# Stack of attention variants, expert layers and quantized LoRA blocks over batches

A Trainium2 kernel in raw Bass, and a series of changes to it. Each change is traced through the code, then its result is given.

The kernel runs `PASSES` = 8 passes, each over two sequences of 256 tokens held as [128, 512] tiles in `x`, `z`, `xn` and `y`. A pass goes through causal, multi-query, linear and arccos attention, two expert stages, an MLP and three LoRA blocks, with normalisations before the stages and inside each block. PE does the matmuls into the PSUM tensor `ps`, ScalarE the table functions, VectorE the elementwise work and residual sums, GpSimd the initial memsets of `v9`, `v33`, `negm` and `z`, and SP the DMA traffic. Each engine except GpSimd runs its own `Fori`, and explicit semaphores order them. The class `Signal` turns a pass index and a stage name into the count to wait for, so `resid` counts one increment for the first memset of `x` and one per write named in `RESID`, while `xin_loaded` and `out_stored` count 16 for each input load and output store, and `out_stored` 16 more for the memset of `z`.

## The inputs

The reference program's inputs, by name, type and shape:

~~~text
L0_attn_x: float32 [16, 256, 128]
L0_attn_WQ: float32 [128, 128]
L0_attn_WK: float32 [128, 128]
L0_attn_WV: float32 [128, 128]
L0_attn_WO: float32 [128, 128]
L0_ffn_Wr: float32 [128, 8]
L0_ffn_br: float32 [8]
L0_ffn_W1: float32 [8, 128, 512]
L0_ffn_b1: float32 [8, 512]
L0_ffn_W2: float32 [8, 512, 128]
L0_ffn_b2: float32 [8, 128]
L1_attn_Wq: float32 [128, 128]
L1_attn_Wk: float32 [128, 128]
L1_attn_Wv: float32 [128, 128]
L1_attn_Wo: float32 [128, 128]
L1_ffn_g1: float32 [128]
L1_ffn_g2: float32 [128]
L1_ffn_Wq: float32 [128, 128]
L1_ffn_Wkc: float32 [32, 128]
L1_ffn_Wvc: float32 [32, 128]
L1_ffn_Wo: float32 [128, 128]
L1_ffn_Wr: float32 [8, 128]
L1_ffn_expert_bias: float32 [8]
L1_ffn_sW1: float32 [128, 128]
L1_ffn_sW2: float32 [128, 128]
L1_ffn_sW3: float32 [128, 128]
L1_ffn_eW1: float32 [8, 128, 128]
L1_ffn_eW2: float32 [8, 128, 128]
L1_ffn_eW3: float32 [8, 128, 128]
L2_attn_wqkv: float32 [128, 384]
L2_attn_wo: float32 [128, 128]
L2_ffn_n1_w: float32 [128]
L2_ffn_qkv_w: float32 [384, 128]
L2_ffn_o_w: float32 [128, 128]
L2_ffn_n2_w: float32 [128]
L2_ffn_gate_w: float32 [8, 128]
L2_ffn_up_w: float32 [512, 128]
L2_ffn_down_w: float32 [128, 512]
L3_attn_w_qkv: float32 [384, 128]
L3_attn_b_qkv: float32 [384]
L3_attn_w_out: float32 [128, 128]
L3_attn_b_out: float32 [128]
L3_ffn_qweights: int32 [6, 128, 128]
L3_ffn_scales: float32 [6, 128, 8]
L3_ffn_biases: float32 [6, 128]
L3_ffn_lora_a: float32 [6, 32, 128]
L3_ffn_lora_b: float32 [6, 128, 32]
L3_ffn_ln_gamma: float32 [3, 128]
L3_ffn_ln_beta: float32 [3, 128]
~~~

## The kernel

This version passes the check below. Parts that the changes do not touch are left out, as marked.

~~~python
from contextlib import ExitStack
import numpy as np
import concourse.bass as bass
from concourse import mybir
ALU = mybir.AluOpType
ACT = mybir.ActivationFunctionType
F32 = mybir.dt.float32
BF16 = mybir.dt.bfloat16
U32 = mybir.dt.uint32
I32 = mybir.dt.int32
AX = mybir.AxisListType
P = 128
BATCH, SEQ = 16, 256
PAIR = 2
TOK = PAIR * SEQ
TILES = TOK // P
PASSES = BATCH // PAIR
HEADS, HD = 16, 8
GROUPS, QUAD = 4, 32
HPG = HEADS // GROUPS
V1 = HD + 1
EXPERTS = 8
FF0 = 512
CH0 = FF0 // P
CAP = max(1, int(SEQ / EXPERTS * 1.25))
MQH, MQD = 4, 32
MV1 = MQD + 1
NEG = -1.0e30
RANK, QGROUP = 32, 16
LIN_EPS = 1e-5
CLIP = float(np.float32(1.0) - np.float32(1e-7))
CLIP_LO = float(np.float32(-1.0) + np.float32(1e-7))
GEO_POWER = -3.2
CONST = [("ident", P), ("blk8", P), ("esel", GROUPS * P), ("keep_kq", 3 * P), ("mean", P), ("aug", 1),
         ("iota", EXPERTS), ("eps5", 1), ("eps6", 1), ("half", 1), ("one", 1), ("ln1024", 1)]
MASKS = [("mask_qk", 2 * P), ("mask_kq", 3 * P), ("before", P), ("ones", P)]
HEADED = [("q", GROUPS * P), ("k", GROUPS * P), ("v", P), ("o", P)]
STAGES = {
    "masks": MASKS,
    "const": CONST,
    "causal0": HEADED,
    "moe0": [("router", EXPERTS), ("rbias", EXPERTS), ("w1", EXPERTS * FF0), ("b1", EXPERTS * CH0),
# ... lines 43 to 45 left out
    "moe1": [("g", 1), ("router", EXPERTS), ("rbias", EXPERTS), ("w1", (EXPERTS + 1) * P), ("w3", (EXPERTS + 1) * P),
             ("w2", (EXPERTS + 1) * P)],
    "linear": HEADED,
    "causal2": [("g", 1)] + HEADED,
    "mlp": [("g", 1), ("router", EXPERTS), ("up", FF0), ("down", FF0)],
    "arccos": [("q", P), ("k", P), ("v", P), ("o", P), ("bq", 1), ("bk", 1), ("bv", P), ("bo", 1)],
    "qlora": [("bias", 6), ("gamma", 3), ("beta", 3), ("scale", 6 * P), ("la", 6 * P), ("lb", 6 * P)],
}
def columns():
    out, at = {}, 0
    for stage, parts in STAGES.items():
        first, names = at, {}
        for name, width in parts:
            names[name] = (at, width)
            at += width
        out[stage] = (first, at, names)
    return out, at
class Signal:
    def __init__(self, sem, counts, ahead=0):
        self.sem, self.base, self.total, self.ahead = sem, {}, 0, ahead
        for stage in sorted(counts, key=ORDER.index):
            self.base[stage] = self.total
            self.total += counts[stage]
    def at(self, it, stage, n=1):
        return it * self.total + (self.ahead + self.base[stage] + n)
ORDER = ["load", "causal0", "moe0", "causal1", "mqa_in", "mqa", "moe1", "linear", "causal2_in", "causal2", "mlp",
         "arccos", "qlora", "block0_in", "block0", "block1_in", "block1", "block2_in", "block2"]
CAUSAL = ("causal0", "causal1", "causal2")
HEADED_STAGES = ("causal0", "causal1", "linear", "causal2")
NORMS = {
    "causal0": ("x", "xn", True, ("resid", "load")),
    "moe0": ("x", "xn", True, ("resid", "causal0")),
    "causal1": ("x", "xn", True, ("resid", "moe0")),
    "mqa_in": ("x", "z", True, ("resid", "causal1")),
    "mqa": ("z", "xn", False, ("norm", "mqa_in")),
    "moe1": ("z", "xn", False, ("resid", "mqa")),
    "linear": ("x", "xn", True, ("resid", "moe1")),
    "causal2_in": ("x", "z", True, ("resid", "linear")),
    "causal2": ("z", "xn", False, ("norm", "causal2_in")),
    "mlp": ("z", "xn", False, ("resid", "causal2")),
    "arccos": ("x", "xn", True, ("resid", "mlp")),
    "qlora": ("x", "z", True, ("resid", "arccos")),
    "block0": ("y", "xn", True, ("resid", "block0_in")),
    "block1": ("y", "xn", True, ("resid", "block1_in")),
    "block2": ("y", "xn", True, ("resid", "block2_in")),
}
RESID = ["load", "causal0", "moe0", "causal1", "mqa", "moe1", "linear", "causal2", "mlp", "arccos",
         "block0_in", "block0", "block1_in", "block1", "block2_in", "block2"]
ESETS = PAIR * GROUPS * 2
MSETS = PAIR * 3
QSETS = PAIR * 2
ASETS = PAIR * 8
ARC_STEPS = 6
def build(nc, x_dram, w_dram, qw_dram, out_dram):
    cols, width = columns()
    with ExitStack() as ctx:
        def sb(name, shape, dt=F32):
            return ctx.enter_context(nc.sbuf_tensor(name, shape, dt))
        def sem(name):
            return ctx.enter_context(nc.semaphore(name))
        def signal(name, counts, ahead=0):
            return Signal(sem(name), counts, ahead)
        skip = cols["masks"][1]
        wts = sb("wts", [P, width - skip])
        weff = sb("weff", [P, 6 * P])
        def W(stage, name):
            at, n = cols[stage][2][name]
            return wts[:, at - skip:at - skip + n]
        def C(name):
            return W("const", name)
        ident_bf = sb("ident_bf", [P, P], BF16)
        mask_qk = sb("mask_qk", [P, 2 * P], BF16)
        mask_kq = sb("mask_kq", [P, 3 * P], BF16)
        before_bf = sb("before_bf", [P, P], BF16)
        ones_bf = sb("ones_bf", [P, P], BF16)
        xin = sb("xin", [P, TOK])
        buf = {n: sb(n, [P, TOK]) for n in ("x", "z", "xn", "y")}
        x, z, xn, y = (buf[n] for n in ("x", "z", "xn", "y"))
        cen = sb("cen", [P, TOK])
        sq = sb("sq", [P, TOK])
# ... lines 126 to 144 left out
        def M(name):
            at, n = cols["masks"][2][name]
            return masks[:, at:at + n]
        lg = sb("lg", [P, TILES, EXPERTS])
        pr = sb("pr", [P, TILES, EXPERTS])
        t8 = sb("t8", [P, TILES, EXPERTS])
        ix = sb("ix", [P, TILES, EXPERTS], U32)
# ... lines 152 to 154 left out
        ohs = sb("ohs", [P, TILES, EXPERTS])
        ohs_bf = sb("ohs_bf", [P, TILES, EXPERTS], BF16)
        wtok = sb("wtok", [P, TILES, EXPERTS])
        s1 = sb("s1", [P, TILES, 1])
        s2 = sb("s2", [P, TILES, 1])
        s3 = sb("s3", [P, TILES, 1])
        s4 = sb("s4", [P, TILES, 1])
        ps = ctx.enter_context(nc.psum_tensor("ps", [P, 8, 512], F32))
        loaded = {s: sem(f"loaded_{s}") for s in STAGES}
        qint_loaded = sem("qint_loaded")
        consts_ready = sem("consts_ready")
        wait_carrier = sem("wait_carrier")
        dequant_step = sem("dequant_step")
        lora_ps = sem("lora_ps")
        weff_ready = sem("weff_ready")
        xin_loaded = sem("xin_loaded")
        out_stored = sem("out_stored")
        LNS = [n for n in NORMS if NORMS[n][2]]
        resid = signal("resid", {r: 1 for r in RESID}, ahead=1)
        norm_mean = signal("norm_mean", {n: 1 for n in LNS})
        norm_cen = signal("norm_cen", {n: 1 for n in LNS})
        norm_sq = signal("norm_sq", {n: 1 for n in NORMS})
        norm_var = signal("norm_var", {n: 1 for n in NORMS})
        norm_ln = signal("norm_ln", {n: 1 for n in NORMS})
        norm_rstd = signal("norm_rstd", {n: 1 for n in NORMS})
        norm_out = signal("norm_out", {n: 1 for n in NORMS})
        qk_ps = signal("qk_ps", {s: 2 * GROUPS for s in HEADED_STAGES} | {"mqa": 2, "arccos": 2 * GROUPS})
        q_ready = signal("q_ready", {s: GROUPS for s in HEADED_STAGES} | {"mqa": 1, "arccos": GROUPS})
        k_ready = signal("k_ready", {s: GROUPS for s in HEADED_STAGES} | {"mqa": 1, "arccos": GROUPS})
        v_ps = signal("v_ps", {s: 1 for s in HEADED_STAGES + ("mqa", "arccos")})
        v_ready = signal("v_ready", {s: 1 for s in HEADED_STAGES + ("mqa", "arccos")})
        max_ps = signal("max_ps", {s: MSETS for s in CAUSAL} | {"mqa": TILES})
        max_done = signal("max_done", {s: MSETS for s in CAUSAL} | {"mqa": TILES})
        negm_ps = signal("negm_ps", {s: 1 for s in CAUSAL + ("mqa",)})
        negm_ready = signal("negm_ready", {s: 1 for s in CAUSAL + ("mqa",)})
        score_ps = signal("score_ps", {s: ESETS for s in HEADED_STAGES} | {"mqa": QSETS, "arccos": ASETS})
        probs_ready = signal("probs_ready", {s: ESETS for s in HEADED_STAGES} | {"mqa": QSETS})
# ... lines 192 to 228 left out
        gelu_ready = signal("gelu_ready", {f"block{i}": 1 for i in range(3)})
        signals = {"resid": resid, "norm": norm_out}
        block = ctx.enter_context(nc.Block())
        def resid_of(stage):
            return z if stage in ("mqa", "causal2") else x
        def norm_pe(pe, it, n):
            src, _, centred, (kind, after) = NORMS[n]
            pe.wait_ge(signals[kind].sem, signals[kind].at(it, after))
            if centred:
                nc.tensor.matmul(ps[:, 0, :], C("mean"), buf[src][:], start=True, stop=True).then_inc(norm_mean.sem, 1)
            pe.wait_ge(norm_sq.sem, norm_sq.at(it, n))
            nc.tensor.matmul(ps[:, 1, :], C("mean"), sq[:], start=True, stop=True).then_inc(norm_var.sem, 1)
# ... lines 241 to 251 left out
        def norm_dve(dve, it, n, gain=None):
            src, dst, centred, (kind, after) = NORMS[n]
            if centred:
                dve.wait_ge(signals[kind].sem, signals[kind].at(it, after))
                dve.wait_ge(norm_mean.sem, norm_mean.at(it, n))
                nc.vector.tensor_tensor(cen[:], buf[src][:], ps[:, 0, :], ALU.subtract).then_inc(norm_cen.sem, 1)
            dve.wait_ge(norm_rstd.sem, norm_rstd.at(it, n))
            if centred:
                nc.vector.tensor_tensor(buf[dst][:], cen[:], rstd[:], ALU.mult).then_inc(norm_out.sem, 1)
            else:
                nc.vector.scalar_tensor_tensor(out=buf[dst][:], in0=buf[src][:], scalar=gain, in1=rstd[:],
                                               op0=ALU.mult, op1=ALU.mult).then_inc(norm_out.sem, 1)
        def rows(j, n):
            return slice(QUAD * j, QUAD * j + n)
        def eset(e):
            return e // (2 * GROUPS), e // 2 % GROUPS, e % 2
        def headed_project_pe(pe, it, s):
            pe.wait_ge(loaded[s], 16)
            pe.wait_ge(norm_out.sem, norm_out.at(it, s))
            for i, w in enumerate(("q", "k")):
                for g in range(GROUPS):
                    nc.tensor.matmul(ps[:, GROUPS * i + g, :], W(s, w)[:, g * P:(g + 1) * P], xn[:],
                                     start=True, stop=True).then_inc(qk_ps.sem, 1)
            pe.wait_ge(q_ready.sem, q_ready.at(it, s, 1))
            values_pe(s, xn, W(s, "v"), P)
        def values_pe(s, src, w, n):
            for t in range(TILES):
                last = nc.tensor.matmul(ps[:, 0, t * n:(t + 1) * n], src[:, t * P:(t + 1) * P], w,
                                        start=True, stop=True)
            last.then_inc(v_ps.sem, 1)
# ... lines 282 to 292 left out
        def headed_project_dve(dve, it, s):
            for g in range(GROUPS):
                dve.wait_ge(qk_ps.sem, qk_ps.at(it, s, GROUPS + g + 1))
                if s == "linear":
                    nc.vector.tensor_scalar(k4[:, g, :], ps[:, GROUPS + g, :], 0.0, None, ALU.max)\
                        .then_inc(k_ready.sem, 1)
                else:
                    nc.vector.tensor_scalar(k4[:, g, :], ps[:, GROUPS + g, :], C("aug"), None, ALU.add)\
                        .then_inc(k_ready.sem, 1)
        def qkv_wait_pe(pe, it, s):
            pe.wait_ge(q_ready.sem, q_ready.at(it, s, GROUPS))
            pe.wait_ge(k_ready.sem, k_ready.at(it, s, GROUPS))
            pe.wait_ge(v_ready.sem, v_ready.at(it, s))
        def mset(m):
            b, part = m // 3, m % 3
            return (b, 0, P, 0, GROUPS) if part == 0 else (b, 1, SEQ, 2 * (part - 1), 2)
# ... lines 309 to 381 left out
        def headed_exp_act(act, it, s):
            for e in range(ESETS):
                act.wait_ge(score_ps.sem, score_ps.at(it, s, e + 1))
                if e >= 3:
                    act.wait_ge(pv_ps.sem, pv_ps.at(it, s, e - 2))
                bank = 2 * (e % 3)
                nc.scalar.activation(probs[:, e % 3, :, 0:3 * P], ps[:, bank:bank + 2, 0:3 * P], ACT.Exp)\
                    .then_inc(probs_ready.sem, 1)
# ... lines 390 to 415 left out
        def attn_out_pe(pe, it, s):
            pe.wait_ge(y_ready.sem, y_ready.at(it, s, PAIR))
            for t in range(TILES):
                last = nc.tensor.transpose(ps[:, 0, t * P:(t + 1) * P], ytok[:, t, :], C("ident"))
            last.then_inc(yT_ps.sem, 1)
            pe.wait_ge(yT_ready.sem, yT_ready.at(it, s))
            nc.tensor.matmul(ps[:, 1, :], W(s, "o"), yT[:], start=True, stop=True).then_inc(o_ps.sem, 1)
        def attn_out_act(act, it, s):
            act.wait_ge(yT_ps.sem, yT_ps.at(it, s))
            nc.scalar.activation(yT[:], ps[:, 0, :], ACT.Copy).then_inc(yT_ready.sem, 1)
        def attn_out_dve(dve, it, s):
            dve.wait_ge(o_ps.sem, o_ps.at(it, s))
            r = resid_of(s)
            if s == "arccos":
                nc.vector.scalar_tensor_tensor(out=r[:], in0=ps[:, 1, :], scalar=W(s, "bo"), in1=r[:],
                                               op0=ALU.add, op1=ALU.add).then_inc(resid.sem, 1)
            else:
                nc.vector.tensor_tensor(r[:], r[:], ps[:, 1, :], ALU.add).then_inc(resid.sem, 1)
        def headed_pe(pe, it, s):
            headed_project_pe(pe, it, s)
            qkv_wait_pe(pe, it, s)
            if s in CAUSAL:
                max_pe(pe, it, s)
            headed_scores_pe(pe, it, s)
            attn_out_pe(pe, it, s)
        def headed_act(act, it, s):
            headed_project_act(act, it, s)
            if s in CAUSAL:
                headed_exp_act(act, it, s)
            attn_out_act(act, it, s)
        def headed_dve(dve, it, s):
            headed_project_dve(dve, it, s)
            if s in CAUSAL:
                max_dve(dve, it, s)
                headed_norm_dve(dve, it, s, 0)
            else:
                linear_mask_dve(dve, it, s)
            headed_norm_dve(dve, it, s, 1)
            attn_out_dve(dve, it, s)
        def mqa_pe(pe, it):
            s = "mqa"
            pe.wait_ge(loaded[s], 16)
            pe.wait_ge(norm_out.sem, norm_out.at(it, s))
            nc.tensor.matmul(ps[:, 2, :], W(s, "q"), xn[:], start=True, stop=True).then_inc(qk_ps.sem, 1)
# ... lines 460 to 521 left out
        def mqa_dve(dve, it):
            s = "mqa"
            dve.wait_ge(qk_ps.sem, qk_ps.at(it, s, 2))
            nc.vector.tensor_copy(k4[:, 0, :], ps[:, 3, :]).then_inc(k_ready.sem, 1)
            for m in range(TILES):
                dve.wait_ge(max_ps.sem, max_ps.at(it, s, m + 1))
                base = MQH * (m % 2)
                nc.vector.tensor_reduce(negm[:, m, 0, :].rearrange("p (j r) -> p j r", r=QUAD)[:, :, HD],
                                        ps[:, base:base + MQH, 0:SEQ], AX.X, ALU.max, negate=True)\
                    .then_inc(max_done.sem, 1)
            dve.wait_ge(negm_ps.sem, negm_ps.at(it, s))
            nc.vector.tensor_copy(q4[:, 1, :], ps[:, 0, :]).then_inc(negm_ready.sem, 1)
            for b in range(PAIR):
                dve.wait_ge(pv_ps.sem, pv_ps.at(it, s, 2 * (b + 1)))
                o = ps[:, 6 + b, 0:2 * MQH * MV1].rearrange("p (h d) -> p h d", d=MV1)
                r = rden[:, b, 0:2 * MQH].unsqueeze(2)
                nc.vector.tensor_copy(r, o[:, :, MQD:MV1]).then_inc(den_step.sem, 1)
                dve.wait_ge(den_step.sem, den_step.at(it, s, 2 * b + 1))
                nc.vector.reciprocal(r, r).then_inc(den_step.sem, 1)
                dve.wait_ge(den_step.sem, den_step.at(it, s, 2 * b + 2))
                nc.vector.tensor_tensor(ytok[:, 2 * b:2 * b + 2, :].rearrange("p t (h d) -> p (t h) d", d=MQD),
                                        o[:, :, 0:MQD], r.broadcast_to([P, 2 * MQH, MQD]), ALU.mult)\
                    .then_inc(y_ready.sem, 1)
            attn_out_dve(dve, it, s)
        def aset(a):
            return a // 8, a // 4 % 2, 2 * (a // 2 % 2), a % 2
        def arccos_pe(pe, it):
            s = "arccos"
            pe.wait_ge(loaded[s], 16)
            pe.wait_ge(norm_out.sem, norm_out.at(it, s))
            for i, w in enumerate(("q", "k")):
# ... lines 553 to 625 left out
        def arccos_dve(dve, it):
            s = "arccos"
            dve.wait_ge(v_ps.sem, v_ps.at(it, s))
            nc.vector.tensor_tensor(v9[:, :, :, 0:HD].rearrange("p t h d -> p (t h) d"),
                                    ps[:, 0, :].rearrange("p (h d) -> p h d", d=HD),
                                    W(s, "bv").unsqueeze(1).broadcast_to([P, TILES, P])
                                    .rearrange("p t (h d) -> p t h d", d=HD), ALU.add).then_inc(v_ready.sem, 1)
            for i in range(2):
# ... lines 634 to 636 left out
            for i, raw in enumerate((y, z)):
                dve.wait_ge(arc_rn.sem, arc_rn.at(it, s, i + 1))
                rn = rstd if i == 0 else xn
                nc.vector.tensor_tensor(raw[:], raw[:], rn[:], ALU.mult).then_inc(arc_unit.sem, 1)
            for g in range(GROUPS):
                dve.wait_ge(qk_ps.sem, qk_ps.at(it, s, GROUPS + g + 1))
# ... lines 643 to 650 left out
            for b in range(PAIR):
                for kt in range(2):
# ... lines 653 to 664 left out
                    last = nc.vector.tensor_tensor(vs[:, b, kt, :, :], v9[:, 2 * b + kt, :, :],
                                                   nsum[:, b, kt, :].unsqueeze(2).broadcast_to([P, HEADS, V1]),
                                                   ALU.mult)
                last.then_inc(vs_ready.sem, 1)
            for b in range(PAIR):
                headed_norm_dve(dve, it, s, b)
            attn_out_dve(dve, it, s)
        def router_pe(pe, it, s):
            pe.wait_ge(norm_out.sem, norm_out.at(it, s))
            pe.wait_ge(loaded[s], 16)
            for t in range(TILES):
                last = nc.tensor.matmul(ps[:, 0, t * EXPERTS:(t + 1) * EXPERTS], xn[:, t * P:(t + 1) * P],
# ... lines 677 to 690 left out
            for e in range(n):
                for t in range(TILES):
                    last = nc.tensor.matmul(ps[:, (e if n > 1 else 5), t * P:(t + 1) * P],
                                            wtok[:, t, e:e + 1].broadcast_to([P, P]), C("ident"),
                                            start=True, stop=True)
                if e in (EXPERTS // 2 - 1, n - 1):
                    last.then_inc(wbc_ps.sem, 1)
        def router_act(act, it, s):
            act.wait_ge(route_shift.sem, route_shift.at(it, s))
            nc.scalar.activation(pr[:], lg[:], ACT.Exp).then_inc(route_exp.sem, 1)
            if s == "moe1":
                act.wait_ge(gap_ready.sem, gap_ready.at(it, s))
                nc.scalar.activation(s2[:], s1[:], ACT.Exp).then_inc(gap_exp.sem, 1)
            act.wait_ge(wbc_ps.sem, wbc_ps.at(it, s))
            if s == "mlp":
                nc.scalar.activation(wbc[:, 0, :], ps[:, 5, :], ACT.Copy).then_inc(wbc_lo.sem, 1)
            else:
                nc.scalar.activation(wbc[:, 0:4, :], ps[:, 0:4, :], ACT.Copy).then_inc(wbc_lo.sem, 1)
        def router_dve(dve, it, s):
            n = 0
            def step(ins, then_max=False):
                nonlocal n
                n += 1
                ins.then_inc(route_step.sem, 1)
                dve.wait_ge(route_step.sem, route_step.at(it, s, n))
                if then_max:
                    dve.sem_inc(wait_carrier)
            full = [P, TILES, EXPERTS]
            dve.wait_ge(logits_ps.sem, logits_ps.at(it, s))
            logits = ps[:, 0, 0:TILES * EXPERTS].rearrange("p (t e) -> p t e", e=EXPERTS)
            if s == "mlp":
                step(nc.vector.tensor_copy(lg[:], logits))
            else:
                step(nc.vector.tensor_tensor(lg[:], logits, W(s, "rbias").unsqueeze(1).broadcast_to(full), ALU.add))
            step(nc.vector.tensor_reduce(s1[:], lg[:], AX.X, ALU.max, negate=True))
            nc.vector.tensor_tensor(lg[:], lg[:], s1[:].broadcast_to(full), ALU.add).then_inc(route_shift.sem, 1)
            dve.wait_ge(route_exp.sem, route_exp.at(it, s))
            step(nc.vector.tensor_reduce(s1[:], pr[:], AX.X, ALU.add))
            step(nc.vector.reciprocal(s2[:], s1[:]))
            step(nc.vector.tensor_tensor(pr[:], pr[:], s2[:].broadcast_to(full), ALU.mult), then_max=True)
            for t in range(TILES):
                nc.vector.max(t8[:, t, :], pr[:, t, :]).then_inc(route_step.sem, 1)
            n += TILES
            dve.wait_ge(route_step.sem, route_step.at(it, s, n))
            dve.sem_inc(wait_carrier)
            first, second = t8[:, :, 0:1], t8[:, :, 1:2]
            if s == "mlp":
                step(nc.vector.tensor_tensor(s1[:], first, second, ALU.add))
                step(nc.vector.tensor_scalar(s2[:], s1[:], 1e-9, None, ALU.add))
                step(nc.vector.reciprocal(s3[:], s2[:]))
                step(nc.vector.tensor_tensor(s4[:], first, s3[:], ALU.mult))
                step(nc.vector.tensor_tensor(s2[:], second, s3[:], ALU.mult))
                nc.vector.tensor_tensor(wtok[:, :, 0:1], s4[:], s2[:], ALU.add).then_inc(weight_ready.sem, 1)
                return
            for t in range(TILES):
                nc.vector.max_index(ix[:, t, :], t8[:, t, :], pr[:, t, :]).then_inc(route_step.sem, 1)
            n += TILES
            dve.wait_ge(route_step.sem, route_step.at(it, s, n))
            step(nc.vector.tensor_copy(ixf[:], ix[:]))
            iota = C("iota").unsqueeze(1).broadcast_to(full)
            step(nc.vector.tensor_tensor(oh1[:], iota, ixf[:, :, 0:1].broadcast_to(full), ALU.is_equal))
            step(nc.vector.tensor_tensor(oh2[:], iota, ixf[:, :, 1:2].broadcast_to(full), ALU.is_equal))
            if s == "moe0":
                step(nc.vector.tensor_tensor(ohs[:], oh1[:], oh2[:], ALU.add))
                nc.vector.tensor_copy(ohs_bf[:], ohs[:]).then_inc(chosen_ready.sem, 1)
                step(nc.vector.tensor_tensor(wtok[:], ohs[:], pr[:], ALU.mult))
                dve.wait_ge(place_ps.sem, place_ps.at(it, s))
                place = ps[:, 1, 0:TILES * EXPERTS].rearrange("p (t e) -> p t e", e=EXPERTS)
                nc.vector.scalar_tensor_tensor(out=wtok[:], in0=place, scalar=float(CAP), in1=wtok[:],
                                               op0=ALU.is_lt, op1=ALU.mult).then_inc(weight_ready.sem, 1)
            else:
                nc.vector.tensor_tensor(s1[:], second, first, ALU.subtract).then_inc(gap_ready.sem, 1)
                dve.wait_ge(gap_exp.sem, gap_exp.at(it, s))
                step(nc.vector.tensor_scalar(s3[:], s2[:], 1.0, None, ALU.add))
                step(nc.vector.reciprocal(s1[:], s3[:]))
                step(nc.vector.tensor_tensor(s4[:], s2[:], s1[:], ALU.mult))
                step(nc.vector.tensor_tensor(oh1[:], oh1[:], s1[:].broadcast_to(full), ALU.mult))
                step(nc.vector.tensor_tensor(oh2[:], oh2[:], s4[:].broadcast_to(full), ALU.mult))
                nc.vector.tensor_tensor(wtok[:], oh1[:], oh2[:], ALU.add).then_inc(weight_ready.sem, 1)
        def wbc_dve(dve, it, s):
            dve.wait_ge(wbc_ps.sem, wbc_ps.at(it, s, 2))
            nc.vector.tensor_copy(wbc[:, 4:8, :], ps[:, 4:8, :]).then_inc(wbc_hi.sem, 1)
# ... lines 773 to 805 left out
        def moe0_dve(dve, it):
            s = "moe0"
            router_dve(dve, it, s)
            wbc_dve(dve, it, s)
            dve.wait_ge(wbc_lo.sem, wbc_lo.at(it, s))
            dve.wait_ge(wbc_hi.sem, wbc_hi.at(it, s))
            for e in range(EXPERTS):
                dve.wait_ge(ffn_ps.sem, ffn_ps.at(it, s, e + 1))
                if e >= 1:
                    dve.wait_ge(ffn_added.sem, ffn_added.at(it, s, e))
                nc.vector.scalar_tensor_tensor(out=tmp, in0=ps[:, 4 + e % 2, :], scalar=W(s, "b2")[:, e:e + 1],
                                               in1=wbc[:, e, :], op0=ALU.add, op1=ALU.mult).then_inc(ffn_taken.sem, 1)
                dve.wait_ge(ffn_taken.sem, ffn_taken.at(it, s, e + 1))
                done = resid if e == EXPERTS - 1 else ffn_added
                nc.vector.tensor_tensor(x[:], x[:], tmp, ALU.add).then_inc(done.sem, 1)
        def moe1_pe(pe, it):
# ... lines 822 to 839 left out
        def moe1_act(act, it):
            s = "moe1"
            router_act(act, it, s)
            for e in range(EXPERTS + 1):
                act.wait_ge(hid_ps.sem, hid_ps.at(it, s, e + 1))
                if e >= 2:
                    act.wait_ge(hid_ready.sem, hid_ready.at(it, s, e - 1))
                nc.scalar.activation(gate[:, e % 2, :], ps[:, 2 * (e % 2), :], ACT.Silu).then_inc(gate_ready.sem, 1)
        def moe1_dve(dve, it):
# ... lines 849 to 853 left out
            for e in range(EXPERTS + 2):
                if e <= EXPERTS:
                    dve.wait_ge(gate_ready.sem, gate_ready.at(it, s, e + 1))
                    if e >= 2:
                        dve.wait_ge(ffn_ps.sem, ffn_ps.at(it, s, e - 1))
                    nc.vector.tensor_tensor(hid[:, e % 2, 0, :], gate[:, e % 2, :], ps[:, 2 * (e % 2) + 1, :], ALU.mult)\
                        .then_inc(hid_ready.sem, 1)
                if e >= 1:
# ... lines 862 to 865 left out
                    if f < EXPERTS:
                        nc.vector.tensor_tensor(tmp, ps[:, 4 + f % 2, :], wbc[:, f, :], ALU.mult)\
                            .then_inc(ffn_taken.sem, 1)
                    else:
# ... lines 870 to 872 left out
            dve.wait_ge(ffn_added.sem, ffn_added.at(it, s, EXPERTS + 1))
            nc.vector.tensor_tensor(x[:], x[:], z[:], ALU.add).then_inc(resid.sem, 1)
        def mlp_pe(pe, it):
            s = "mlp"
# ... lines 877 to 885 left out
        def mlp_act(act, it):
            s = "mlp"
            router_act(act, it, s)
            for c in range(CH0):
                act.wait_ge(hid_ps.sem, hid_ps.at(it, s, c + 1))
                nc.scalar.activation(hid[:, 0, c, :], ps[:, c, :], ACT.Silu).then_inc(hid_ready.sem, 1)
        def mlp_dve(dve, it):
            s = "mlp"
            router_dve(dve, it, s)
            dve.wait_ge(wbc_lo.sem, wbc_lo.at(it, s))
            dve.wait_ge(ffn_ps.sem, ffn_ps.at(it, s))
            nc.vector.tensor_tensor(tmp, ps[:, 4, :], wbc[:, 0, :], ALU.mult).then_inc(ffn_taken.sem, 1)
            dve.wait_ge(ffn_taken.sem, ffn_taken.at(it, s))
            nc.vector.tensor_tensor(z[:], z[:], tmp, ALU.add).then_inc(ffn_added.sem, 1)
            dve.wait_ge(ffn_added.sem, ffn_added.at(it, s))
            nc.vector.tensor_tensor(x[:], x[:], z[:], ALU.add).then_inc(resid.sem, 1)
        def qlora_pe(pe, it):
            pe.wait_ge(weff_ready, 1)
            pe.wait_ge(norm_out.sem, norm_out.at(it, "qlora"))
            for i in range(3):
                s = f"block{i}"
                if i:
                    pe.wait_ge(resid.sem, resid.at(it, f"block{i - 1}"))
                nc.tensor.matmul(ps[:, 2, :], weff[:, 2 * i * P:(2 * i + 1) * P], z[:], start=True, stop=True)\
                    .then_inc(lin_ps.sem, 1)
# ... lines 911 to 914 left out
        def qlora_act(act, it):
            for i in range(3):
                s = f"block{i}"
                norm_act(act, it, s, "eps5")
                act.wait_ge(norm_out.sem, norm_out.at(it, s))
                nc.scalar.activation(sq[:], xn[:], ACT.Gelu, scale=W("qlora", "gamma")[:, i:i + 1],
                                     bias=W("qlora", "beta")[:, i:i + 1]).then_inc(gelu_ready.sem, 1)
        def qlora_dve(dve, it):
            for i in range(3):
# ... lines 924 to 926 left out
                nc.vector.tensor_scalar(y[:], ps[:, 2, :], bias[:, 2 * i:2 * i + 1], None, ALU.add)\
                    .then_inc(resid.sem, 1)
                norm_dve(dve, it, s)
                dve.wait_ge(lin_ps.sem, lin_ps.at(it, s, 2))
                if i < 2:
                    nc.vector.scalar_tensor_tensor(out=z[:], in0=ps[:, 3, :], scalar=bias[:, 2 * i + 1:2 * i + 2],
                                                   in1=z[:], op0=ALU.add, op1=ALU.add).then_inc(resid.sem, 1)
                else:
                    nc.vector.scalar_tensor_tensor(out=y[:], in0=ps[:, 3, :], scalar=bias[:, 2 * i + 1:2 * i + 2],
                                                   in1=z[:], op0=ALU.add, op1=ALU.add).then_inc(lin_sum.sem, 1)
                    dve.wait_ge(lin_sum.sem, lin_sum.at(it, s))
                    nc.vector.tensor_tensor(z[:], x[:], y[:], ALU.add).then_inc(resid.sem, 1)
        lin_sum = signal("lin_sum", {"block2": 1})
        @block.sync
        def _(sp):
            def load(s):
                first, end, _ = cols[s]
                into = masks if s == "masks" else wts[:, first - skip:end - skip]
                sp.dma_start(into, w_dram[:, first:end]).then_inc(loaded[s], 16)
            for s in ("masks", "const", "causal0"):
                load(s)
            sp.dma_start(xin[:], x_dram[:, 0:TOK]).then_inc(xin_loaded, 16)
            sp.dma_start(qint, qw_dram).then_inc(qint_loaded, 16)
            load("qlora")
            for s in list(STAGES)[3:-1]:
                load(s)
            with sp.Fori(0, PASSES - 1) as it:
                sp.wait_ge(resid.sem, resid.at(it, "load"))
                sp.sem_inc(wait_carrier)
                sp.dma_start(xin[:], x_dram[:, bass.ds(it * TOK + TOK, TOK)]).then_inc(xin_loaded, 16)
                sp.wait_ge(resid.sem, resid.at(it, "block2"))
                sp.sem_inc(wait_carrier)
                sp.dma_start(out_dram[:, bass.ds(it * TOK, TOK)], z[:]).then_inc(out_stored, 16)
            sp.wait_ge(resid.sem, PASSES * resid.total + 1)
            sp.dma_start(out_dram[:, (PASSES - 1) * TOK:], z[:]).then_inc(out_stored, 16)
            sp.wait_ge(out_stored, (PASSES + 1) * 16)
        @block.gpsimd
        def _(pool):
            nc.gpsimd.memset(v9[:], 1.0).then_inc(consts_ready, 1)
            nc.gpsimd.memset(v33[:], 1.0).then_inc(consts_ready, 1)
            nc.gpsimd.memset(negm[:], 0.0).then_inc(consts_ready, 1)
            nc.gpsimd.memset(z[:], 0.0).then_inc(out_stored, 16)
        CONSTS = 8
        @block.tensor
        def _(pe):
            pe.wait_ge(loaded["const"], 16)
            pe.wait_ge(consts_ready, CONSTS)
            pe.wait_ge(loaded["qlora"], 16)
            for i in range(6):
                last = nc.tensor.matmul(ps[:, i // 4, i % 4 * P:(i % 4 + 1) * P],
                                        W("qlora", "la")[0:RANK, i * P:(i + 1) * P],
                                        W("qlora", "lb")[0:RANK, i * P:(i + 1) * P], start=True, stop=True)
            last.then_inc(lora_ps, 1)
            pe.wait_ge(weff_ready, 1)
            with pe.Fori(0, PASSES) as it:
                norm_pe(pe, it, "causal0")
                headed_pe(pe, it, "causal0")
                norm_pe(pe, it, "moe0")
                moe0_pe(pe, it)
                norm_pe(pe, it, "causal1")
                headed_pe(pe, it, "causal1")
                norm_pe(pe, it, "mqa_in")
                pe.wait_ge(loaded["mqa"], 16)
                norm_pe(pe, it, "mqa")
                mqa_pe(pe, it)
                pe.wait_ge(loaded["moe1"], 16)
                norm_pe(pe, it, "moe1")
                moe1_pe(pe, it)
                norm_pe(pe, it, "linear")
                headed_pe(pe, it, "linear")
                norm_pe(pe, it, "causal2_in")
                pe.wait_ge(loaded["causal2"], 16)
                norm_pe(pe, it, "causal2")
                headed_pe(pe, it, "causal2")
                pe.wait_ge(loaded["mlp"], 16)
                norm_pe(pe, it, "mlp")
                mlp_pe(pe, it)
                norm_pe(pe, it, "arccos")
                arccos_pe(pe, it)
                norm_pe(pe, it, "qlora")
                qlora_pe(pe, it)
        @block.scalar
        def _(act):
            act.wait_ge(loaded["const"], 16)
            act.wait_ge(consts_ready, CONSTS)
            with act.Fori(0, PASSES) as it:
                norm_act(act, it, "causal0", "eps5")
                headed_act(act, it, "causal0")
                norm_act(act, it, "moe0", "eps5")
                moe0_act(act, it)
                norm_act(act, it, "causal1", "eps5")
                headed_act(act, it, "causal1")
                norm_act(act, it, "mqa_in", "eps5")
                norm_act(act, it, "mqa", "eps6")
                mqa_act(act, it)
                norm_act(act, it, "moe1", "eps6")
                moe1_act(act, it)
                norm_act(act, it, "linear", "eps5")
                headed_act(act, it, "linear")
                norm_act(act, it, "causal2_in", "eps5")
                norm_act(act, it, "causal2", "eps6")
                headed_act(act, it, "causal2")
                norm_act(act, it, "mlp", "eps6")
                mlp_act(act, it)
                norm_act(act, it, "arccos", "eps5")
                arccos_act(act, it)
                norm_act(act, it, "qlora", "eps5")
                qlora_act(act, it)
        @block.vector
        def _(dve):
            dve.wait_ge(loaded["const"], 16)
            dve.wait_ge(loaded["masks"], 16)
            nc.vector.tensor_copy(ident_bf[:], C("ident")).then_inc(consts_ready, 1)
            nc.vector.tensor_copy(mask_qk[:], M("mask_qk")).then_inc(consts_ready, 1)
            nc.vector.tensor_copy(mask_kq[:], M("mask_kq")).then_inc(consts_ready, 1)
            nc.vector.tensor_copy(before_bf[:], M("before")).then_inc(consts_ready, 1)
            nc.vector.tensor_copy(ones_bf[:], M("ones")).then_inc(consts_ready, 1)
            dve.wait_ge(qint_loaded, 16)
            nc.vector.tensor_copy(weff[:], qint).then_inc(dequant_step, 1)
            nc.vector.memset(x[:], 0.0).then_inc(resid.sem, 1)
            dve.wait_ge(dequant_step, 1)
            nc.vector.tensor_scalar(weff[:], weff[:], 1.0 / 7.5, -1.0, ALU.mult, ALU.add).then_inc(dequant_step, 1)
            dve.wait_ge(dequant_step, 2)
            dve.wait_ge(loaded["qlora"], 16)
            nc.vector.tensor_tensor(weff[:], weff[:], W("qlora", "scale"), ALU.mult).then_inc(dequant_step, 1)
            dve.wait_ge(dequant_step, 3)
            dve.wait_ge(lora_ps, 1)
            nc.vector.tensor_tensor(weff[:], weff[:], ps[:, 0:2, :].rearrange("p a b -> p (a b)")[:, 0:6 * P], ALU.add)\
                .then_inc(weff_ready, 1)
            with dve.Fori(0, PASSES) as it:
                dve.wait_ge(resid.sem, it * resid.total + 1)
                dve.wait_ge(xin_loaded, it * 16 + 16)
                nc.vector.tensor_copy(x[:], xin[:]).then_inc(resid.sem, 1)
                norm_dve(dve, it, "causal0")
                headed_dve(dve, it, "causal0")
                norm_dve(dve, it, "moe0")
                moe0_dve(dve, it)
                norm_dve(dve, it, "causal1")
                headed_dve(dve, it, "causal1")
                dve.wait_ge(out_stored, it * 16 + 16)
                norm_dve(dve, it, "mqa_in")
                norm_dve(dve, it, "mqa", W("mqa", "g"))
                mqa_dve(dve, it)
                norm_dve(dve, it, "moe1", W("moe1", "g"))
                moe1_dve(dve, it)
                norm_dve(dve, it, "linear")
                headed_dve(dve, it, "linear")
                norm_dve(dve, it, "causal2_in")
                norm_dve(dve, it, "causal2", W("causal2", "g"))
                headed_dve(dve, it, "causal2")
                norm_dve(dve, it, "mlp", W("mlp", "g"))
                mlp_dve(dve, it)
                norm_dve(dve, it, "arccos")
                arccos_dve(dve, it)
                norm_dve(dve, it, "qlora")
                qlora_dve(dve, it)
def _constants():
    p = np.arange(P)
# ... lines 1085 to 1092 left out
    def col(v):
        return np.full((P, 1), v, np.float32)
    return {"ident": np.eye(P, dtype=np.float32), "blk8": (head[:, None] == head[None, :]).astype(np.float32),
            "esel": esel.reshape(P, -1), "mask_qk": np.concatenate([zero, mask_q], 1),
# ... lines 1097 to 1100 left out
            "iota": np.tile(np.arange(EXPERTS, dtype=np.float32), (P, 1)), "eps5": col(1e-5), "eps6": col(1e-6),
            "half": col(0.5), "one": col(1.0), "ln1024": col(np.log(1024.0))}
def _quadrants(w):
    out = np.zeros((P, GROUPS, HPG, QUAD), w.dtype)
    out[:, :, :, :HD] = w.reshape(P, GROUPS, HPG, HD)
    return out.reshape(P, GROUPS * P)
def _rows(v):
    return np.broadcast_to(v.reshape(1, -1), (P, v.size))
def _side(w):
    return w.transpose(1, 0, 2).reshape(w.shape[1], -1)
def _chunks(w):
    n, h, o = w.shape
    return w.reshape(n, h // P, P, o).transpose(2, 0, 1, 3).reshape(P, -1)
def kernel(**inputs):
    import concourse.bacc as bacc
    from concourse.bass_utils import run_bass_kernel_spmd
    a = {k: np.asarray(v) for k, v in inputs.items()}
    def headed(q, k, v, o):
        return {"q": _quadrants(q), "k": _quadrants(k), "v": v, "o": o}
    def tall(w):
        return np.concatenate([w, np.zeros((P - w.shape[0], w.shape[1]), w.dtype)], 0)
    qkv2, lin, qkv3 = a["L2_ffn_qkv_w"].T, a["L2_attn_wqkv"], a["L3_attn_w_qkv"].T
    b3 = a["L3_attn_b_qkv"]
    both = {n: np.concatenate([a[f"L1_ffn_e{n}"], a[f"L1_ffn_s{n}"][None]], 0) for n in ("W1", "W2", "W3")}
    parts = {
        "masks": _constants(),
        "const": _constants(),
        "causal0": headed(a["L0_attn_WQ"].T, a["L0_attn_WK"].T, a["L0_attn_WV"].T, a["L0_attn_WO"].T),
        "moe0": {"router": a["L0_ffn_Wr"], "rbias": _rows(a["L0_ffn_br"]), "w1": _side(a["L0_ffn_W1"]),
                 "b1": a["L0_ffn_b1"].reshape(EXPERTS * CH0, P).T, "w2": _chunks(a["L0_ffn_W2"]), "b2": a["L0_ffn_b2"].T},
        "causal1": headed(a["L1_attn_Wq"].T, a["L1_attn_Wk"].T, a["L1_attn_Wv"].T, a["L1_attn_Wo"].T),
        "mqa": {"g": a["L1_ffn_g1"][:, None], "q": a["L1_ffn_Wq"].T, "k": np.tile(a["L1_ffn_Wkc"].T, (1, MQH)),
# ... lines 1133 to 1151 left out
    args = [nc.dram_tensor(n, v.shape, mybir.dt.from_np(v.dtype), kind="ExternalInput").ap() for n, v in arrays.items()]
    args.append(nc.dram_tensor("out_dram", (P, BATCH * SEQ), F32, kind="ExternalOutput").ap())
    build(nc, *args)
    r = run_bass_kernel_spmd(nc, [arrays], core_ids=[0])
    got = r.results[0]["out_dram"]
    return np.ascontiguousarray(got.T).reshape(BATCH, SEQ, P)
~~~

## The check

Each version is built for the chip and then run in the instruction-level simulator with its race detector on. The run must end, and the outputs must be finite and agree with the reference within bounds. A version can fail by a data race (a PSUM bank conflict among them), a semaphore race, a deadlock, NaN or inf, wrong values, a read of memory that it has not written, or a refusal by the build. The simulator fills memory that was never written with NaN and refuses most reads of bytes that still belong to an earlier tile.

## Change 1, to the kernel above

~~~diff
--- before.py
+++ after.py
@@ -170,7 +170,7 @@
         xin_loaded = sem("xin_loaded")
         out_stored = sem("out_stored")
         LNS = [n for n in NORMS if NORMS[n][2]]
-        resid = signal("resid", {r: 1 for r in RESID}, ahead=1)
+        resid = signal("resid", {r: 1 for r in RESID})
         norm_mean = signal("norm_mean", {n: 1 for n in LNS})
         norm_cen = signal("norm_cen", {n: 1 for n in LNS})
         norm_sq = signal("norm_sq", {n: 1 for n in NORMS})
~~~

The change drops `ahead=1` from `resid`, so every count that `resid.at` returns is one lower, while the increment on the `x` memset and the waits written with `+ 1` stay. Two things are to be checked: whether SP's waits at "load" and "block2" still follow the last read of `xin` and the last write of `z`, and whether each `NORMS` wait on `resid` still follows its stage's residual write.

`RESID` holds 16 names, so `resid.total` is 16 and `resid.at(0, "load")` is now 1. The `x` memset raises `resid` to 1 before the loop, while the copy of `xin` into `x` raises it to 2. SP's first wait is therefore met by the memset, and SP may issue the second load of `xin` while the vector engine is still building `weff`. The copy in pass 0 waits for `xin_loaded` 16, the first load, but the second load takes that count to 32. Its read of `xin` has no order against that write: a data race. At "block2" the count is 16, reached by "block2_in", one increment before the final write of `z`.

The `NORMS` waits fall short too: "causal0" asks for 1, the memset, so PE's mean matmul may read `x` ahead of the copy. That fault is met second. PE enters its loop only after `weff_ready`, raised by the vector instruction just before the copy, whereas the early load's wait needs only the memset.

Verdict: it fails with a data race.

Result: the version failed with a data race.

~~~text
RaceCondition: Single-core race (core 0)
READ(xin) without proper synchronization with prior op WRITE(xin) that updates xin_loaded to 32, but this READ only waited on xin_loaded >= 16. The prior op is SDMA packets on HWDGE queue of SP (qSPDynamicHW) engines 0,1,2,3,4,5,6,7,8,9,10,11,12,13,14,15 (#14 on engine 0).
Prior Instruction I-83 :  SP DMACopy out=[dt.float32@xin_set:[[512, 128], [1, 512]], R64[SP_bcreg0_lo:SP_bcreg0_hi]] in=[dt.float32@x_dram_set:R[SP_tmp_81][[4096, 128], [1, 512]], R64[SP_bcreg0_lo:SP_bcreg0_hi]] queue=qSPDynamicHW mode=Copy oob_is_err=True cce_op=AluOpType.bypass single_packet=False ant_dge_precooked=True  update:S[xin_loaded]+=16
[cut]
~~~

## Change 2, to the kernel above

~~~diff
--- before.py
+++ after.py
@@ -1063,7 +1063,7 @@
                 moe0_dve(dve, it)
                 norm_dve(dve, it, "causal1")
                 headed_dve(dve, it, "causal1")
-                dve.wait_ge(out_stored, it * 16 + 16)
+                dve.wait_ge(out_stored, it * 16)
                 norm_dve(dve, it, "mqa_in")
                 norm_dve(dve, it, "mqa", W("mqa", "g"))
                 mqa_dve(dve, it)
~~~

The change lowers the `out_stored` count that the vector engine awaits before `norm_dve` of "mqa_in" from `it * 16 + 16` to `it * 16`. Two things are to be checked: whether the GpSimd memset of `z` is ordered before the first pass's write of `z`, and whether each later pass writes `z` only after the previous pass's store has finished reading it.

On GpSimd the memsets of `v9`, `v33` and `negm` each raise `consts_ready` by 1; with five vector copies they make `CONSTS = 8`. The memset of `z` comes after them and raises only `out_stored`, by 16. In pass 0 the vector engine now waits for `out_stored` 0, which holds from the start. `norm_dve` of "mqa_in" then waits on `resid`, `norm_mean` and `norm_rstd`, none of which the `z` memset raises, and writes `buf[dst][:]`, which is `z`. Two engines write the same bytes with no order between them: a data race. Three whole stages precede this write in the vector engine's program, but no semaphore orders it after the memset.

In pass 1 the wait asks for 16, which the memset alone supplies; the store of pass 0 takes the count to 32. The vector engine may thus overwrite `z` while that DMA still reads it. This second fault needs a store, issued only after "block2" of pass 0, so the memset's conflict in pass 0 is met first.

Verdict: it fails with a data race.

Result: the version failed with a data race.

~~~text
RaceCondition: Single-core race (core 0)
WRITE(z) without proper synchronization with prior op WRITE(z) which is Pool instruction #8, but this WRITE is only synchronized with Pool instructions through #7.
Prior Instruction I-101 :  PL Memset out=[dt.float32@z_set:[[512, 128], [1, 512]]] mode=Const constant=0  update:S[out_stored]+=16
Current Instruction I-3959 : DVE TensorTensor wait:S[norm_rstd]>=R[DVE_tmp_3956] out=[dt.float32@z_set:[[512, 128], [1, 512]]] in=[dt.float32@cen_set:[[512, 128], [1, 512]], dt.float32@rstd_set:[[512, 128], [1, 512]]] op=AluOpType.mult  update:S[norm_out]++1
~~~

## Change 3, to the kernel above

~~~diff
--- before.py
+++ after.py
@@ -61,13 +61,13 @@
         out[stage] = (first, at, names)
     return out, at
 class Signal:
-    def __init__(self, sem, counts, ahead=0):
-        self.sem, self.base, self.total, self.ahead = sem, {}, 0, ahead
+    def __init__(self, sem, counts):
+        self.sem, self.base, self.total = sem, {}, 0
         for stage in sorted(counts, key=ORDER.index):
             self.base[stage] = self.total
             self.total += counts[stage]
     def at(self, it, stage, n=1):
-        return it * self.total + (self.ahead + self.base[stage] + n)
+        return it * self.total + (self.base[stage] + n)
 ORDER = ["load", "causal0", "moe0", "causal1", "mqa_in", "mqa", "moe1", "linear", "causal2_in", "causal2", "mlp",
          "arccos", "qlora", "block0_in", "block0", "block1_in", "block1", "block2_in", "block2"]
 CAUSAL = ("causal0", "causal1", "causal2")
@@ -103,8 +103,8 @@
             return ctx.enter_context(nc.sbuf_tensor(name, shape, dt))
         def sem(name):
             return ctx.enter_context(nc.semaphore(name))
-        def signal(name, counts, ahead=0):
-            return Signal(sem(name), counts, ahead)
+        def signal(name, counts):
+            return Signal(sem(name), counts)
         skip = cols["masks"][1]
         wts = sb("wts", [P, width - skip])
         weff = sb("weff", [P, 6 * P])
@@ -170,7 +170,7 @@
         xin_loaded = sem("xin_loaded")
         out_stored = sem("out_stored")
         LNS = [n for n in NORMS if NORMS[n][2]]
-        resid = signal("resid", {r: 1 for r in RESID}, ahead=1)
+        resid = signal("resid", {r: 1 for r in RESID})
         norm_mean = signal("norm_mean", {n: 1 for n in LNS})
         norm_cen = signal("norm_cen", {n: 1 for n in LNS})
         norm_sq = signal("norm_sq", {n: 1 for n in NORMS})
@@ -957,15 +957,14 @@
                 sp.wait_ge(resid.sem, resid.at(it, "block2"))
                 sp.sem_inc(wait_carrier)
                 sp.dma_start(out_dram[:, bass.ds(it * TOK, TOK)], z[:]).then_inc(out_stored, 16)
-            sp.wait_ge(resid.sem, PASSES * resid.total + 1)
+            sp.wait_ge(resid.sem, PASSES * resid.total)
             sp.dma_start(out_dram[:, (PASSES - 1) * TOK:], z[:]).then_inc(out_stored, 16)
-            sp.wait_ge(out_stored, (PASSES + 1) * 16)
+            sp.wait_ge(out_stored, PASSES * 16)
         @block.gpsimd
         def _(pool):
             nc.gpsimd.memset(v9[:], 1.0).then_inc(consts_ready, 1)
             nc.gpsimd.memset(v33[:], 1.0).then_inc(consts_ready, 1)
             nc.gpsimd.memset(negm[:], 0.0).then_inc(consts_ready, 1)
-            nc.gpsimd.memset(z[:], 0.0).then_inc(out_stored, 16)
         CONSTS = 8
         @block.tensor
         def _(pe):
@@ -1043,7 +1042,6 @@
             nc.vector.tensor_copy(ones_bf[:], M("ones")).then_inc(consts_ready, 1)
             dve.wait_ge(qint_loaded, 16)
             nc.vector.tensor_copy(weff[:], qint).then_inc(dequant_step, 1)
-            nc.vector.memset(x[:], 0.0).then_inc(resid.sem, 1)
             dve.wait_ge(dequant_step, 1)
             nc.vector.tensor_scalar(weff[:], weff[:], 1.0 / 7.5, -1.0, ALU.mult, ALU.add).then_inc(dequant_step, 1)
             dve.wait_ge(dequant_step, 2)
@@ -1054,7 +1052,7 @@
             nc.vector.tensor_tensor(weff[:], weff[:], ps[:, 0:2, :].rearrange("p a b -> p (a b)")[:, 0:6 * P], ALU.add)\
                 .then_inc(weff_ready, 1)
             with dve.Fori(0, PASSES) as it:
-                dve.wait_ge(resid.sem, it * resid.total + 1)
+                dve.wait_ge(resid.sem, it * resid.total)
                 dve.wait_ge(xin_loaded, it * 16 + 16)
                 nc.vector.tensor_copy(x[:], xin[:]).then_inc(resid.sem, 1)
                 norm_dve(dve, it, "causal0")
@@ -1063,7 +1061,7 @@
                 moe0_dve(dve, it)
                 norm_dve(dve, it, "causal1")
                 headed_dve(dve, it, "causal1")
-                dve.wait_ge(out_stored, it * 16 + 16)
+                dve.wait_ge(out_stored, it * 16)
                 norm_dve(dve, it, "mqa_in")
                 norm_dve(dve, it, "mqa", W("mqa", "g"))
                 mqa_dve(dve, it)
~~~

The change removes the initial memsets of `x` and `z` with their increments, removes `ahead` from `Signal`, and lowers the explicit `resid` and `out_stored` counts to match. Two things are to be checked: whether every `resid` wait, through `at` or explicit, names the increment of the write it needs, and whether the `out_stored` waits still cover each store of `z` before its reuse and the kernel's end.

`RESID` has 16 names, so `at` gives `it * 16` plus the stage's base plus 1. No increment precedes the loop now, and the copy of `xin` is the first in each pass: "load" of pass 0 is 1, "causal0" 2, and "block2" 16, the add that writes `z` from `x` and `y`. The explicit wait `it * resid.total` asks for 16 in pass 1, so the copy into `x` follows that add's read of `x`. In pass 0 it asks for 0, and the copy writes the whole of `x`. SP's last wait, 128, is the eighth "block2". Each count names its own write.

SP stores `z` in 7 trips and once after them, 8 stores of 16, and nothing else printed raises `out_stored`. Pass `it` waits for `it * 16`, every earlier store in full, before "mqa_in" writes `z`. That wait precedes "block2", so only one store is in flight. Pass 0 has no store to await and no memset to follow, and its "mqa_in" writes the whole of `z` before any printed line reads it. The closing wait, 128, covers all eight stores.

Verdict: it passes the check.

Result: the version passed the check.
